# A change to a kernel

A Trainium2 kernel in raw Bass. Each change is traced through the code before it is run; then its result is given, and at the end why.

## The inputs

From the reference program:

~~~python
kernel_name = 'mk_perceiver_d2_seqx_r4_9c1bb4'
~~~

The reference program's inputs, by name, type and shape:

~~~text
x: float32 [1, 256, 512]
ctx_2048: float32 [1, 4096, 512]
mask_BxS2_bk0: bool [1, 4096]
L0_attn_wq: float32 [512, 512]
L0_attn_wk: float32 [512, 512]
L0_attn_wv: float32 [512, 512]
L0_attn_wo: float32 [512, 512]
L0_ffn_gate_w: float32 [32, 512]
L0_ffn_w11: float32 [32, 256, 512]
L0_ffn_w33: float32 [32, 256, 512]
L0_ffn_w22: float32 [32, 512, 256]
L0_ffn_sw1: float32 [512, 512]
L0_ffn_sw2: float32 [512, 512]
L0_ffn_sw3: float32 [512, 512]
L1_attn_Wq: float32 [2048, 512]
L1_attn_bq: float32 [2048]
L1_attn_Wk: float32 [512, 512]
L1_attn_bk: float32 [512]
L1_attn_Wv: float32 [512, 512]
L1_attn_bv: float32 [512]
L1_attn_Wo: float32 [512, 2048]
L1_attn_bo: float32 [512]
L1_attn_key_weights: float32 [32]
L1_ffn_gate_w: float32 [512, 8]
L1_ffn_w_gate: float32 [8, 512, 352]
L1_ffn_w_up: float32 [8, 512, 352]
L1_ffn_w_down: float32 [8, 352, 512]
L1_ffn_sw_gate: float32 [512, 704]
L1_ffn_sw_up: float32 [512, 704]
L1_ffn_sw_down: float32 [704, 512]
~~~

## The kernel

This version passes the check below. Parts that the changes do not touch are left out, as marked.

~~~python
from contextlib import ExitStack
import concourse.bass as bass
from concourse import mybir
F32 = mybir.dt.float32
BF16 = mybir.dt.bfloat16
F32R = mybir.dt.float32r
ALU = mybir.AluOpType
ACT = mybir.ActivationFunctionType
AX = mybir.AxisListType
P = 128
T = 256
TA = T // P
D = 512
DC = D // P
S2 = 4096
# ... lines 16 to 21 stand in the diff
XT = XS // P
XHA = P // XC
XSCALE = 0.25
KR = 3 * XC + 2
XK = XS // 2
# ... lines 27 to 33 left out
LAGP = 7
PVLAG = 2
TURN_UNIT = 4
TURN_AT = 2 * (XP + TURN_UNIT - LAGP)
S_BANKS = [4, 5, 7]
class Count:
    def __init__(self, sem):
        self.sem, self.n = sem, 0
    def inc(self, ins, by=1):
# ... lines 43 to 47 left out
class Area:
    def __init__(self, nc, lo, hi):
        self.nc, self.base, self.hi = nc, lo, hi
    def at(self, kib, name, shape, dt=F32):
        n = size(dt)
        for d in shape[1:]:
            n *= d
        assert self.base + kib * 1024 + n <= self.hi, (name, kib, n)
        self.end = kib + n / 1024
        return self.nc.alloc_sbuf_tensor_at(name, shape, dt, offset=self.base + int(kib * 1024))
# ... lines 58 to 66 left out
    def sem(name):
        return ctx.enter_context(nc.semaphore(name))
    g.sem = sem
    g.bank = ctx.enter_context(nc.psum_tensor("bank", [P, 8, 512], F32))
    g.ident = sb("ident", [P, P])
    g.identb = sb("identb", [P, P], BF16)
# ... lines 73 to 87 left out
    g.area = Area(nc, base, base + g.arena_size)
# ... lines 89 to 97 left out
def norm_dve(g, dve, k, link):
    nc = g.nc
    for a in range(TA):
        ins = nc.vector.bn_stats(g.stats[:, a, :], g.X[:, a, :])
    link(ins)
    for a in range(TA):
        ins = nc.vector.bn_aggr(g.mv[:, a, :], g.stats[:, a, :])
# ... lines 105 to 113 left out
    for a in range(TA):
        nc.vector.tensor_scalar(g.xn[:, a, :], g.X[:, a, :], g.mv[:, a, 0:1], g.rstd[:, a, :],
                                ALU.subtract, ALU.mult).then_inc(g.xn_ready, 1)
# ... lines 117 to 121 left out
def norm_turn_act(g, act, k):
    for a in range(TA):
        act.wait_ge(g.xn_turned, TA * (k - 1) + a + 1)
        g.nc.scalar.copy(g.xnT[:, :, a * P:a * P + P],
                         g.bank[:, 6 + a, :].rearrange("p (d t) -> p d t", d=DC)).then_inc(g.xnT_ready, 1)
# ... lines 127 to 132 left out
def cross_attention_0(g, x, ctx_rows, ctx_vt, first_loads):
    nc, sem, bank, ident, X, xn = g.nc, g.sem, g.bank, g.ident, g.X, g.xn
    dve_step = g.dve_step
    at = g.area.at
    kst = at(32, "kst", [P, 2, XK], F32R)
    qst = at(64, "qst", [P, XH, D], F32R)
# ... lines 139 to 148 left out
    identr = at(172.5, "identr", [P, P], F32R)
# ... lines 150 to 166 left out
    negmax_turned = sem("negmax_turned")
    negmax_stacked = sem("negmax_stacked")
# ... lines 169 to 181 left out
    with nc.Block() as block:
        @block.sync
        def _(sp):
# ... lines 185 to 191 left out
            def load_stack(h, half):
                if half == 0:
                    sp.wait_ge(split_stored, 16 * h + 16)
                if h >= 2:
                    sp.wait_ge(scores, XT * (h - 2) + XT // 2 * (half + 1))
                for row, part in K_ROWS:
                    keys = kscratch[h, part].rearrange("(c s) n -> c (s n)", c=XC)
                    for j in range(2):
                        lo = half * XK // 2
                        sp.dma_start(kst[64 * j + row:64 * j + row + XC, h % 2, lo:lo + XK // 2].bitcast(F32),
                                     keys[:, j * XK + lo:j * XK + lo + XK // 2]).then_inc([stack_lo, stack_hi][half][h % 2], 16)
            def load_q(h):
                for row, part in Q_ROWS:
                    for j in range(2):
                        sp.dma_start(qst[64 * j + row:64 * j + row + XC, h, :].bitcast(F32),
                                     qsplit[XC * (h % XHA):XC * (h % XHA) + XC, part, h // XHA, :].bitcast(F32)).then_inc(stack_lo[h % 2], 16)
# ... lines 208 to 237 left out
            sp.wait_ge(scores, XT * (XH - 1))
            sp.wait_ge(o_stored[0], 16 * XH // 2)
            sp.wait_ge(o_stored[1], 16 * (XH // 2 - 1))
            for h in range(XH - 1):
                load_nd(h)
            sp.wait_ge(o_copied, XH)
            sp.dma_start(oscratch[XH - 1], osb[:, 1, :]).then_inc(o_stored[1], 16)
            sp.wait_ge(o_stored[1], 16 * XH // 2)
            load_nd(XH - 1)
        @block.gpsimd
        def _(pool):
            for j in range(2):
                nc.gpsimd.memset(qst[64 * j + 32:64 * j + 34, 0, :].bitcast(F32), 0.0).then_inc(const_set, 1)
# ... lines 251 to 256 left out
            for j in range(2):
                nc.gpsimd.memset(kst[64 * j + 32:64 * j + 34, 0, 0:XK // 2].bitcast(F32), 1.0).then_inc(const_set, 1)
            pool.wait_ge(const_set, 4)
            def split(h):
# ... lines 261 to 265 left out
                nc.gpsimd.tensor_tensor(ksplit[:, 1, :], kraw[:, h % 2, :], ksplit[:, 0, :].bitcast(F32),
                                        ALU.subtract).then_inc(split_step, 1)
# ... lines 268 to 275 left out
            for j in range(2):
                nc.gpsimd.memset(kst[64 * j + 32:64 * j + 34, 0, XK // 2:XK].bitcast(F32), 1.0).then_inc(const_set, 1)
# ... lines 278 to 280 left out
            for j in range(2):
                nc.gpsimd.memset(kst[64 * j + 32:64 * j + 34, 1, :].bitcast(F32), 1.0).then_inc(const_set, 1)
            for j in range(2):
                nc.gpsimd.memset(qst[64 * j + 32:64 * j + 34, 1:XH, :].bitcast(F32), 0.0).then_inc(const_set, 1)
            pool.wait_ge(const_set, 10)
            nc.gpsimd.tensor_copy(identr[:, :], ident[:, :]).then_inc(g.ident_ready, 1)
            pool.wait_ge(g.ident_ready, 3)
            nc.gpsimd.tensor_copy(g.identb[:, :], ident[:, :]).then_inc(g.ident_ready, 1)
# ... lines 289 to 294 left out
            for h in range(XH):
# ... lines 296 to 301 left out
                nc.gpsimd.tensor_tensor(nsplit[:, :, 33:98:64], both, nsplit[:, :, 32:97:64].bitcast(F32),
                                        ALU.subtract).then_inc(nsplit_step, 1)
# ... lines 304 to 308 left out
        def _(dve):
            def link(ins):
                dve.wait_ge(dve_step.sem, dve_step.inc(ins))
            dve.wait_ge(x_loaded, 16)
            norm_dve(g, dve, 0, link)
            for a in range(TA):
                dve.wait_ge(g.xn_ready, a + 1)
                nc.vector.tensor_copy(qsplit[:, 0, a], xn[:, a, :]).then_inc(qsplit_ready, 1)
                dve.wait_ge(qsplit_ready, 2 * a + 1)
                nc.vector.tensor_tensor(qsplit[:, 1, a], xn[:, a, :], qsplit[:, 0, a].bitcast(F32), ALU.subtract).then_inc(qsplit_ready, 1)
            for h in range(XH):
                for r in range(XP):
                    dve.wait_ge(pre_scores, XP * h + r + 1)
                    nc.vector.tensor_reduce(pm[:, h % 2, r % 4, r // 4:r // 4 + 1], bank[:, 2 * (r % 2):2 * (r % 2) + 2, :],
                                            AX.XY, ALU.max).then_inc(pre_reduced, 1)
                dve.wait_ge(pre_reduced, XP * (h + 1))
                nc.vector.tensor_reduce(negmax[:, h % 2, :], pm[:, h % 2], AX.X, ALU.max, negate=True).then_inc(negmax_ready, 1)
            for a in range(TA):
                dve.wait_ge(nd_loaded[a], 16 * XHA)
                for q in range(1, 4):
                    link(nc.vector.tensor_tensor(nd[a][:, 0], nd[a][:, 0], nd[a][:, q], ALU.add))
                link(nc.vector.reciprocal(nd[a][:, 1, 1, :], nd[a][:, 0, 1, :]))
                link(nc.vector.tensor_tensor(nd[a][:, 0, 0, :], nd[a][:, 0, 0, :], nd[a][:, 1, 1, :], ALU.mult))
                nc.vector.tensor_tensor(X[:, a, :], X[:, a, :], nd[a][:, 0, 0, :], ALU.add).then_inc(x_final, 1)
            dve.wait_ge(x_final, TA)
        @block.scalar
        def _(act):
            def copy_o(h):
                act.wait_ge(pv_done, XG * (h + 1))
                if h >= 2:
                    act.wait_ge(o_stored[h % 2], h // 2 * 16)
                nc.scalar.copy(osb[:, h % 2, :], bank[:, 6, :]).then_inc(o_copied, 1)
            def stack_negmax(h):
                act.wait_ge(negmax_turned, h + 1)
                for j in range(2):
                    rows = slice(64 * j + 32, 64 * j + 34)
                    nc.scalar.copy(qst[rows, h, :], bank[rows, s_bank(h - 1, TURN_AT), :]).then_inc(negmax_stacked, 1)
            act.wait_ge(kraw_loaded[0], 16)
            nc.scalar.copy(ksplit[:, 0, :], kraw[:, 0, :]).then_inc(split_step, 1)
            norm_act(g, act, 0)
            for row, part in Q_ROWS:
                act.wait_ge(qsplit_ready, part + 1)
                for j in range(2):
                    nc.scalar.dma_start(qst[64 * j + row:64 * j + row + XC, 0, :].bitcast(F32),
                                        qsplit[0:XC, part, 0, :].bitcast(F32)).then_inc(stack_lo[0], 16)
            stack_negmax(0)
            for h in range(XH):
                for n in range(XT):
                    if n == TURN_AT and h < XH - 1:
                        stack_negmax(h + 1)
                    act.wait_ge(scores, XT * h + n + 1)
                    if n % 4 == 0 and not (h == 0 and n < PR):
                        act.wait_ge(pv_done, XG * h + n // 4 + 1 - PR // 4)
                    nc.scalar.activation(probs[:, (XT * h + n) % PR, :], bank[:, s_bank(h, place(n)), :], ACT.Exp,
                                         scale=XSCALE).then_inc(probs_ready, 1)
                    if n == 4 and h > 0:
                        copy_o(h - 1)
            copy_o(XH - 1)
        @block.tensor
        def _(pe):
# ... lines 369 to 391 left out
            def score(h, n):
# ... lines 393 to 399 left out
                nc.tensor.matmul(bank[:, s_bank(h, slot), :], kst[64 * j:64 * j + KR, h % 2, m * P:m * P + P],
                                 qst[64 * j:64 * j + KR, h, :], start=True, stop=True).then_inc(scores, 1)
            def pv(h, q, half):
                cols = slice(D // 2 * half, D // 2 * half + D // 2)
                if half == 0:
# ... lines 405 to 409 left out
                for e in range(4):
                    n = 4 * q + e
                    ins = nc.tensor.matmul(bank[32 * e:32 * e + 32, 6, cols], vext[:, h % 2, chunk(n), :], probs[:, (XT * h + n) % PR, cols],
                                           start=q == 0 and half == 0, stop=q == XG - 1 and half == 1)
                if half == 1:
                    ins.then_inc(pv_done, 1)
            def late_score(h, n):
                s = n - 2 * LAGP
                if 0 <= s < XT and h < XH:
# ... lines 419 to 421 left out
            def late_values(h, i):
                q, half = divmod(i - LAGP - 1 - PVLAG, 2)
                if 0 <= q and h < XH:
                    pv(h, q, half)
                elif q < 0 and h > 0:
                    pv(h - 1, XG + q, half)
# ... lines 428 to 434 stand in the diff
            pe.wait_ge(const_set, 12)
            pe.wait_ge(g.ident_ready, 3)
            for h in range(XH):
                for i in range(XP):
                    if i == TURN_UNIT:
                        turn(h)
                    for e in range(2):
# ... lines 442 to 458 stand in the diff
    jobs = [("k", 0, a) for a in range(TA)] + [("v", 0, a) for a in range(TA)]
    jobs += [("q", c, a) for c in range(NQ // 512) for a in range(TA)]
    at = lambda kib, what, shape: area_at(kib, f"{name}_{what}", shape)
# ... lines 462 to 466 left out
    qT = at(kib + 20, "qT", [P, q_tiles, T])
    kT = at(2 * kib + 20, "kT", [P, 4, T])
    soft = at(2 * kib + 24, "soft", [P, SR, 3 * P])
# ... lines 470 to 476 stand in the diff
    rden = g.rden
    proj_done = sem(name + "_proj_done")
    rot_step = Count(sem(name + "_rot_step"))
# ... lines 480 to 493 left out
    wo_hi = sem(name + "_wo_hi")
    wo_lo = sem(name + "_wo_lo")
    out_done = sem(name + "_out_done")
    rot_jobs = [j for j, (kind, c, a) in enumerate(jobs) if kind != "v"]
    v_jobs = [j for j, (kind, c, a) in enumerate(jobs) if kind == "v"]
    with nc.Block() as block:
        @block.sync
        def _(sp):
            first_loads(sp)
            if later_loads:
                sp.wait_ge(proj_done, len(jobs))
                later_loads(sp)
        @block.tensor
        def _(pe):
            norm_turn_pe(g, pe, k)
            pe.wait_ge(g.xnT_ready, TA * k)
            for s, n in loaded:
                pe.wait_ge(s, n)
            def project(j):
                kind, c, a = jobs[j]
                if j >= 4:
                    if jobs[j - 4][0] == "v":
# ... lines 516 to 518 left out
                for d in range(DC):
                    ins = nc.tensor.matmul(bank[:, j % 4, :], g.xnT[:, d, a * P:a * P + P],
                                           w[kind][:, d, 512 * c:512 * c + 512], start=d == 0, stop=d == DC - 1)
                ins.then_inc(proj_done, 1)
            def turn(r):
                kind, c, a = jobs[rot_jobs[r]]
                pe.wait_ge(rotated, r + 1)
                if r >= 2:
                    pe.wait_ge(turn_copied, r - 1)
                src = (ktok if kind == "k" else qtok)[:, a, 512 * c:512 * c + 512]
# ... lines 529 to 534 stand in the diff
                while r < len(rot_jobs) and rot_jobs[r] <= j - 2:
                    turn(r)
# ... lines 537 to 543 stand in the diff
                    pe.wait_ge(maxed, 2 * n - 2)
                b, r0, q, kt = bank[:, n % 2, :], dk * (n % per), n // per, kv_tile_of(n)
                nc.tensor.matmul(b[:, 0:P], qT[r0:r0 + dk, q, 0:P], kT[r0:r0 + dk, kt, 0:P], start=True, stop=True)
                nc.tensor.matmul(b[:, P:3 * P], qT[r0:r0 + dk, q, P:T], kT[r0:r0 + dk, kt, :],
                                 start=True, stop=True).then_inc(s_ready, 1)
            def turn_probs(n):
# ... lines 550 to 552 left out
                for f in range(3):
                    ins = nc.tensor.transpose(bank[:, 2 + n % 2, f * P:f * P + P], soft[:, n % SR, f * P:f * P + P], g.ident[:, :])
                ins.then_inc(p_turned, 1)
            def values(n):
                pe.wait_ge(pt_copied, n + 1)
                q, r0, v0 = n // per, dk * (n % per), v_col_of(n)
                if n % per == 0 and q >= 2:
                    pe.wait_ge(ao_lo, q - 1)
                b = bank[r0:r0 + dk, 4 + q % 2, :]
# ... lines 562 to 571 stand in the diff
                    keep_busy()
                if 0 <= n - SR + 1 < heads:
                    turn_probs(n - SR + 1)
# ... lines 575 to 581 stand in the diff
                        pe.wait_ge(ao_lo, q_tiles if q else q_tiles - 1)
                    cols = slice(a * P, a * P + P)
                    for n, (l, r) in enumerate(((aohi, wo_high), (aolo, wo_high), (aohi, wo_rest))):
                        ins = nc.tensor.matmul(bank[:, 6 + a, :], l[:, q, cols], r[:, q, :],
                                               start=q == 0 and n == 0, stop=q == q_tiles - 1 and n == 2)
                ins.then_inc(out_done, 1)
        @block.vector
        def _(dve):
# ... lines 590 to 592 left out
            def rotate(r):
                kind, c, a = jobs[rot_jobs[r]]
                j = rot_jobs[r]
                dve.wait_ge(proj_done, j + 1)
# ... lines 597 to 602 left out
                cos = tab[:, a, 0, :].unsqueeze(1).to_broadcast([P, 512 // dk, dk])
# ... lines 604 to 625 left out
            for r in range(len(rot_jobs)):
                rotate(r)
                if r == 1:
                    for a in range(TA):
                        j = v_jobs[a]
                        dve.wait_ge(proj_done, j + 1)
# ... lines 632 to 635 left out
            def mask_max(n):
                dve.wait_ge(s_ready, n + 1)
                if n >= SR:
                    dve.wait_ge(p_turned, n - SR + 1)
                if n >= 2:
                    dve.wait_ge(exp_done, 2 * n - 2)
                for a, cols in enumerate((slice(0, P), slice(P, 3 * P))):
                    nc.vector.tensor_tensor_reduce(soft[:, n % SR, cols], bank[:, n % 2, cols], g.causal[:, cols], -1.0, HIGHEST,
                                                   ALU.add, ALU.min, nmax[:, n % 2, a:a + 1]).then_inc(maxed, 1)
            def invert(n):
# ... lines 646 to 648 left out
                nc.vector.tensor_scalar(soft[:, n % SR, 0:P], soft[:, n % SR, 0:P], rden[:, n % 2, 0:1], None, ALU.mult)
                nc.vector.tensor_scalar(soft[:, n % SR, P:3 * P], soft[:, n % SR, P:3 * P], rden[:, n % 2, 1:2], None,
                                        ALU.mult).then_inc(normed, 1)
            def rest_ao(q):
# ... lines 653 to 658 stand in the diff
                if 0 <= n - 1 < heads:
# ... lines 660 to 682 stand in the diff
            norm_turn_act(g, act, k)
            for r in range(len(rot_jobs)):
                kind, c, a = jobs[rot_jobs[r]]
                act.wait_ge(turned, r + 1)
                dst = kT if kind == "k" else qT
                nc.scalar.copy(dst[:, 4 * c:4 * c + 4, a * P:a * P + P],
                               bank[:, 4 + r % 2, :].rearrange("p (f t) -> p f t", f=4)).then_inc(turn_copied, 1)
            def exps(n):
                act.wait_ge(maxed, 2 * n + 2)
                if n >= 2:
                    act.wait_ge(inverted, n - 1)
                for a, cols in enumerate((slice(0, P), slice(P, 3 * P))):
                    nc.scalar.activation(soft[:, n % SR, cols], soft[:, n % SR, cols], ACT.Exp, scale=-1.0, bias=nmax[:, n % 2, a:a + 1],
                                         accum_out=denom[:, n % 2, a:a + 1]).then_inc(exp_done, 1)
            def copy_turned(n):
                act.wait_ge(p_turned, n + 1)
                if n >= 2:
                    act.wait_ge(pv_done, n - 1)
                nc.scalar.copy(turned_sb[:, n % 2, :], bank[:, 2 + n % 2, 0:3 * P]).then_inc(pt_copied, 1)
# ... lines 702 to 724 stand in the diff
    ahi = at(parts_at + 6, "ahi", [P, 4, T], F32R)
    alo = at(parts_at + 10, "alo", [P, 4, T], F32R)
    xhi = at(parts_at + 14, "xhi", [P, DC, T], F32R)
    xlo = at(parts_at + 18, "xlo", [P, DC, T], F32R)
    gates = Gates()
    gates.z = at(parts_at + 22, "z", [P, TA, E])
    gates.s = at(parts_at + 22.25, "s", [P, TA, E])
    gates.c = at(parts_at + 22.5, "c", [P, TA, E])
    gates.t = at(parts_at + 22.75, "t", [P, TA, E])
    gates.r = at(parts_at + 23, "r", [P, TA, E])
    gates.g8 = at(parts_at + 23.25, "g8", [P, TA, 8])
    gates.m = at(parts_at + 23.375, "m", [P, TA, 8])
    gates.one = at(parts_at + 23.5, "one", [P, TA, 1])
    gates.gt = at(0, "gt", [P, TA, E])
    gates.eq = at(0.25, "eq", [P, TA, E])
    gates.pre = at(0.5, "pre", [P, TA, E])
    gates.m8 = at(0.75, "m8", [P, TA, 8])
    cT = at(parts_at + 23.625, "cT", [E, T])
    cscratch = nc.dram_tensor(name + "_cscratch", [E, T], F32, kind="Internal").ap()
# ... lines 744 to 747 left out
    c_turned = sem(name + "_c_turned")
    c_copied = sem(name + "_c_copied")
    c_stored = sem(name + "_c_stored")
    c_first = sem(name + "_c_first")
# ... lines 752 to 759 stand in the diff
    act_made = sem(name + "_act_made")
    act_hi = sem(name + "_act_hi")
    act_ready = sem(name + "_act_ready")
    down_done = sem(name + "_down_done")
    def over_units(eng, step):
        for n in range(2):
            for j in range(U):
                step(n, n, j)
        for n in range(2, 6):
            for j in range(U):
                step(n, n % 4, j)
        if E > 8:
            with eng.Fori(1, E // 4 - 1) as i:
                for s in range(2, 6):
                    for j in range(U):
                        step(i * 4 + s, s % 4, j)
        for n in range(N - 4, N):
            for j in range(U):
                step(n, n % 4, j)
    def place(s, j):
        return (U * s + j) % 4
    def later(n, s, j, d):
        q, jj = divmod(j + d, U)
        if isinstance(n, int) and n + q >= N:
            return None
        return n + q, (s + q) % 4, jj
    def cut_high(act, n, s, j):
        if j == 0:
            act.wait_ge(raw_loaded[s % 2], (n - s % 2) * 8 + 16)
        if not (isinstance(n, int) and n < R):
            act.wait_ge(down_done, (n - R) * U + (j + 1))
        nc.scalar.copy(hi[s % R][:, j, :], raw[s % 2][:, j, :]).then_inc(w_hi, 1)
    def cut_rest(dve, n, s, j):
        dve.wait_ge(w_hi, n * U + (j + 1))
        nc.vector.tensor_tensor(lo[s % R][:, j, :], raw[s % 2][:, j, :], hi[s % R][:, j, :].bitcast(F32),
                                ALU.subtract).then_inc(w_lo, 1)
    with nc.Block() as block:
# ... lines 797 to 804 left out
        def _(sp):
            first_loads(sp)
            for n in range(2, N):
                if n == 4:
                    spread_c(sp)
                sp.wait_ge(w_lo, U * (n - 1))
                sp.dma_start(raw[n % 2][:, :, :].rearrange("p u w -> p (u w)"), wall[n]).then_inc(raw_loaded[n % 2], 16)
            if later_loads:
                later_loads(sp)
        @block.tensor
        def _(pe):
# ... lines 816 to 825 left out
            def down(n, s, j, last=False):
# ... lines 827 to 830 left out
                for a in range(TA):
                    for p, (l, w) in enumerate(((ahi, hi[s % R]), (alo, hi[s % R]), (ahi, lo[s % R]))):
                        ins = nc.tensor.matmul(bank[:, 4 + a, :], l[0:r, b, a * P:a * P + P], w[0:r, j, dn:dn + D],
                                               start=isinstance(n, int) and n == 0 and j == 0 and p == 0, stop=last and p == 2,
                                               skip_group_check=True)
                ins.then_inc(down_done, 1)
            def step(n, s, j):
                b, u, r = place(s, j), n * U + j, rows[j]
                pe.wait_ge(w_lo, u + 1)
                if not (isinstance(n, int) and u < 4):
                    pe.wait_ge(act_made, u - 3)
                for m in range(2):
                    for d in range(DC):
                        c = (m * DC + d) * P
                        for p, (w, xs) in enumerate(((hi[s % R], xhi), (hi[s % R], xlo), (lo[s % R], xhi))):
                            ins = nc.tensor.matmul(bank[0:r, b, m * T:m * T + T], w[:, j, c:c + r], xs[:, d, :],
                                                   start=d == 0 and p == 0, stop=d == DC - 1 and p == 2)
                ins.then_inc(gu_ready, 1)
                if isinstance(n, int) and u == AHEAD - 2:
                    pe.wait_ge(c_ready, 1)
                    for a in range(TA):
                        ins = nc.tensor.transpose(bank[0:E, 7, a * P:a * P + P], gates.c[:, a, :], g.ident[:, :])
# ... lines 853 to 855 left out
                elif not (isinstance(n, int) and n == 0):
                    down(n - 1, (s - 1) % 4, U - 2 + j)
            over_units(pe, step)
            down(N - 1, (N - 1) % 4, U - 2)
# ... lines 860 to 871 stand in the diff
            else:
                act.wait_ge(z_ready, 1)
                nc.scalar.activation(gates.s[:, :, :], bank[:, 6, 0:TA * E].rearrange("p (a e) -> p a e", a=TA), ACT.Exp,
                                     scale=-1.0).then_inc(gate_exp, 1)
            def step(n, s, j):
                b, u, r = place(s, j), n * U + j, rows[j]
                act.wait_ge(gu_ready, u + 1)
                if not (isinstance(n, int) and u < 4):
                    act.wait_ge(act_made, u - 3)
                nc.scalar.activation(silu[0:r, b, :], bank[0:r, b, 0:T], ACT.Silu).then_inc(silu_ready, 1)
                act.wait_ge(act_made, u + 1)
                if not (isinstance(n, int) and u < 4):
                    act.wait_ge(down_done, u - 3)
                nc.scalar.copy(ahi[0:r, b, :], acts[0:r, b % 2, :]).then_inc(act_hi, 1)
                if later(n, s, j, AHEAD):
                    cut_high(act, *later(n, s, j, AHEAD))
            over_units(act, step)
        @block.vector
        def _(dve):
# ... lines 891 to 899 stand in the diff
                dve.wait_ge(z_ready, 1)
                if choose == "softmax":
                    link(nc.vector.tensor_copy(G.z[:, :, :], bank[:, 6, 0:TA * E].rearrange("p (a e) -> p a e", a=TA)))
                    link(nc.vector.tensor_reduce(G.one[:, :, :], G.z[:, :, :], AX.X, ALU.max))
                    nc.vector.tensor_tensor(G.t[:, :, :], G.z[:, :, :], G.one[:, :, :].to_broadcast([P, TA, E]),
                                            ALU.subtract).then_inc(gate_in, 1)
# ... lines 906 to 908 left out
                    link(nc.vector.tensor_tensor(G.s[:, :, :], G.s[:, :, :], G.one[:, :, :].to_broadcast([P, TA, E]), ALU.mult))
                else:
                    dve.wait_ge(gate_exp, 1)
                    link(nc.vector.tensor_copy(G.z[:, :, :], bank[:, 6, 0:TA * E].rearrange("p (a e) -> p a e", a=TA)))
                    link(nc.vector.tensor_scalar(G.s[:, :, :], G.s[:, :, :], 1.0, None, ALU.add))
                    link(nc.vector.reciprocal(G.s[:, :, :], G.s[:, :, :]))
                def keep_top(out, val, n, top):
# ... lines 916 to 918 left out
                    least = G.m8[:, :, top - 1:top].to_broadcast([P, TA, n])
# ... lines 920 to 924 left out
                    link(nc.vector.tensor_tensor(pre, pre, G.one[:, :, :].to_broadcast([P, TA, n]), ALU.add))
# ... lines 926 to 928 left out
                if choose == "softmax":
                    keep_top(G.r[:, :, :], G.z, E, 2)
                    nc.vector.tensor_tensor(G.c[:, :, :], G.s[:, :, :], G.r[:, :, :], ALU.mult).then_inc(c_ready, 1)
                else:
# ... lines 933 to 935 left out
                    link(nc.vector.tensor_scalar(G.g8[:, :, :], G.m[:, :, :], 1.0, 1e30, ALU.subtract, ALU.mult))
                    for op, row in ((ALU.mult, G.m), (ALU.add, G.g8)):
                        for a in range(TA):
                            link(nc.vector.tensor_tensor(z4[:, a], z4[:, a], row[:, a, :].unsqueeze(2).to_broadcast([P, 8, 4]), op))
                    keep_top(G.r[:, :, :], G.z, E, 6)
# ... lines 941 to 943 left out
                    link(nc.vector.tensor_tensor(G.c[:, :, :], G.c[:, :, :], G.one[:, :, :].to_broadcast([P, TA, E]), ALU.mult))
# ... lines 945 to 947 left out
            nc.vector.tensor_copy(cT[:, :], bank[0:E, 7, 0:T]).then_inc(c_copied, 1)
            def step(n, s, j):
                b, u, r = place(s, j), n * U + j, rows[j]
                shared = isinstance(n, int) and n < 2
                dve.wait_ge(silu_ready, u + 1)
                if not shared:
                    c = cb[0:r, bass.ds(n - 2, 1), :].rearrange("p e t -> p (e t)")
                    nc.vector.tensor_tensor(silu[0:r, b, :], silu[0:r, b, :], c, ALU.mult).then_inc(weighted, 1)
                    dve.wait_ge(weighted, u - (2 * U - 1))
# ... lines 957 to 963 stand in the diff
                    dve.wait_ge(down_done, u - 3)
                nc.vector.tensor_tensor(alo[0:r, b, :], acts[0:r, b % 2, :], ahi[0:r, b, :].bitcast(F32),
                                        ALU.subtract).then_inc(act_ready, 1)
                if isinstance(n, int) and n == 1 and j == U - 1:
                    dve.wait_ge(c_first, 16)
                if isinstance(n, int) and n == 5 and j == U - 1:
                    dve.wait_ge(c_spread, 16)
            over_units(dve, step)
            dve.wait_ge(down_done, U * N)
            for a in range(TA):
                link(nc.vector.tensor_tensor(X[:, a, :], X[:, a, :], bank[:, 4 + a, :], ALU.add))
def cross_attention_1(g, k, ctxT, ctxT_loaded, ctx_chunks, mask, first_loads, later_loads):
    nc, sem, bank, X = g.nc, g.sem, g.bank, g.X
    at = g.area.at
    M = S2
    MC = M // 512
    MI = M // T
    MP = 4
# ... lines 982 to 984 left out
    xhi = at(52, "x1_xhi", [P, DC, T], F32R)
    xlo = at(56, "x1_xlo", [P, DC, T], F32R)
# ... lines 987 to 1005 left out
    w_hi = sem("x1_w_hi")
    w_lo = sem("x1_w_lo")
# ... lines 1008 to 1017 left out
    with nc.Block() as block:
        @block.sync
        def _(sp):
            sp.dma_start(mask8[:, :], mask.partition_broadcast(P)).then_inc(mask_loaded, 16)
            first_loads(sp)
            for c in range(MC):
                if c in (4, 5):
                    sp.wait_ge(s_ready, TA * (c - 4) + TA)
                if c == 6:
                    sp.wait_ge(s_masked, TA * MC)
                sp.dma_start(nat[c][:, :, :], ctx_chunks[c]).then_inc(nat_loaded[c], 16)
            later_loads(sp)
        @block.tensor
        def _(pe):
            norm_turn_pe(g, pe, k)
            pe.wait_ge(x_lo, 1)
            for c in range(MC):
                pe.wait_ge(w_lo, c + 1)
# ... lines 1036 to 1053 left out
            def read(i):
                c = i // 2
                pe.wait_ge(p_lo, i + 1)
                if i % 2 == 0:
                    pe.wait_ge(w_lo, MC + c + 1)
                for t in range(2):
                    m = 2 * i + t
                    for a in range(TA):
                        cols = slice(a * P, a * P + P)
# ... lines 1063 to 1072 left out
        def _(dve):
            def link(ins):
                dve.wait_ge(g.dve_step.sem, g.dve_step.inc(ins))
            def cut_rest(c):
                x, rest, _ = chunk(c)
                dve.wait_ge(w_hi, c + 1)
                nc.vector.tensor_tensor(rest[:, :, :], x[:, :, :], whi[c % 2][:, :, :].bitcast(F32),
                                        ALU.subtract).then_inc(w_lo, 1)
# ... lines 1081 to 1083 left out
            nc.vector.tensor_tensor(xlo[:, :, :], g.xnT[:, :, :], xhi[:, :, :].bitcast(F32), ALU.subtract).then_inc(x_lo, 1)
# ... lines 1085 to 1101 left out
            for i in range(MI):
                dve.wait_ge(p_hi, i + 1)
                nc.vector.tensor_tensor(plo[:, i % 4].rearrange("p t n -> p (t n)"), bank[:, 4 + i % 2, :],
                                        phi[:, i % 4].rearrange("p t n -> p (t n)").bitcast(F32), ALU.subtract).then_inc(p_lo, 1)
# ... lines 1106 to 1117 left out
        def _(act):
            def cut_high(c):
                x, _, loaded = chunk(c)
                act.wait_ge(loaded, 16)
                if 2 <= c < MC + 2:
                    act.wait_ge(s_ready, TA * (c - 1))
                elif c >= MC + 2:
                    act.wait_ge(pv_done, 2 * (c - MC - 1))
                nc.scalar.copy(whi[c % 2][:, :, :], x[:, :, :]).then_inc(w_hi, 1)
            def exps(q):
                for a in range(TA):
                    cols = slice(q * M // MP, (q + 1) * M // MP)
                    nc.scalar.activation(pr[:, a, cols], pr[:, a, cols], ACT.Exp, scale=SC, bias=nmx[:, a:a + 1],
                                         accum_out=sums[:, a, q:q + 1]).then_inc(exp_done, 1)
            norm_act(g, act, k)
            cut_high(0)
            norm_turn_act(g, act, k)
            act.wait_ge(g.xnT_ready, TA * k)
            nc.scalar.copy(xhi[:, :, :], g.xnT[:, :, :]).then_inc(x_hi, 1)
            for c in range(1, MC + 1):
                cut_high(c)
            act.wait_ge(maxed, 1)
            exps(0)
            for i in range(MI):
                act.wait_ge(p_turned, i + 1)
                if i >= 4:
                    act.wait_ge(pv_done, i - 3)
                nc.scalar.copy(phi[:, i % 4].rearrange("p t n -> p (t n)"), bank[:, 4 + i % 2, :]).then_inc(p_hi, 1)
                if i == 0:
                    cut_high(MC + 1)
                    exps(1)
                elif i % 2 and 3 <= i < MI - 1:
                    cut_high(MC + (i + 1) // 2)
                if i in (3, 6):
                    exps(2 + i // 6)
H0, K0 = 16, 32
H1, K1, KV1 = 32, 64, 8
E0, I0 = 32, 256
E1, I1 = 8, 352
BIAS = 512 + 512 + 2048 + D
def perceiver(nc, ins, out):
    with ExitStack() as ctx:
        g = setup(nc, ctx)
        sem, at = g.sem, g.area.at
# ... lines 1162 to 1172 left out
        w_attn0_loaded = sem("w_attn0_loaded")
        raw0 = [at(kib, f"raw0_{s}", [P, I0 // P, 2 * DC * P + D]) for s, kib in enumerate((156, 168))]
        raw0_loaded = [sem(f"raw0_loaded{s}") for s in range(2)]
# ... lines 1176 to 1189 left out
        def loads_a(sp, part):
            sp.dma_start(w_attn0[:, part], ins["w_attn0"][:, part]).then_inc(w_attn0_loaded, 16)
            if part:
# ... lines 1193 to 1197 left out
        def loads_b(sp):
            for n in range(2):
                sp.dma_start(raw0[n][:, :, :].rearrange("p u w -> p (u w)"), ins["wall0"][n]).then_inc(raw0_loaded[n], 16)
# ... lines 1201 to 1210 left out
            sp.dma_start(bias1[:, :], ins["bias1"].partition_broadcast(P)).then_inc(bias1_loaded, 16)
            sp.dma_start(wo1[:, :, :], ins["wo1"]).then_inc(wo1_loaded, 16)
            load_raw1(sp, 0)
# ... lines 1214 to 1227 stand in the diff
                   {"q": wq1, "k": wk1, "v": wv1, "o": wo1},
                   at(94, "wo1_high", [P, 16, D], F32R), at(130, "wo1_rest", [P, 16, D], F32R), {"q": table1[:, 0], "k": table1[:, 1]}, kw1,
                   {"k": b[:, 0:512], "v": b[:, 512:1024], "q": b[:, 1024:3072], "o": b[:, 3072:]},
# ... lines 1231 to 1237 stand in the diff
            def _(sp):
                sp.dma_start(out.rearrange("(a p) d -> p a d", p=P), g.X[:, :, :]).then_inc(out_stored, 16)
                sp.wait_ge(out_stored, 16)
def kernel(**inputs):
# ... lines 1242 to 1263 left out
    def all_experts(gate, up, down, width):
        n, U = gate.shape[0], -(-width // P)
        out = np.zeros((n, P, U, 2 * DC * P + D), down.dtype)
        for m, w in enumerate((gate, up)):
            wide = np.zeros((n, D, U * P), w.dtype)
# ... lines 1269 to 1308 left out
    ins = {n: nc.dram_tensor(n, a.shape, mybir.dt.from_np(a.dtype), kind="ExternalInput").ap() for n, a in arrays.items()}
# ... lines 1310 to 1313 left out
~~~

## The check

Each version is built for the chip and then run in the instruction-level simulator with its race detector on. The run must end, and the outputs must be finite and agree with the reference within bounds. A version can fail by a data race, a semaphore race, a deadlock, NaN or inf, wrong values, a read of memory that it has not written, or a refusal by the build. The simulator fills memory that was never written with NaN and refuses most reads of bytes that still belong to an earlier tile.

## Change 1, to the kernel above

~~~diff
--- before.py
+++ after.py
@@ -16,6 +16,7 @@
 EPS = 1e-5
 HIGHEST = 3.4e38
 SR = 3
+WU = 2 * DC * P + D
 XH = 16
 XC = T // XH
 XS = S2 * D // T
@@ -428,7 +429,9 @@
             def keep_busy(i):
                 if i == 0:
                     pe.wait_ge(pre_reduced, XP * XH)
-                nc.tensor.matmul(bank[:, i % 4, :], identr[:, :], identr[:, :].unsqueeze(1).to_broadcast([P, 4, P]), start=True, stop=True)
+                for j in range(2):
+                    nc.tensor.matmul(bank[:, 2 * (i // 2 % 2) + j, :], qst[64 * j:64 * j + KR, XH - 1, 0:P],
+                                     kst[64 * j:64 * j + KR, (XH - 1) % 2, 0:512], start=True, stop=True)
             for r in range(XP):
                 for j in (1, 0):
                     pre(0, r, j)
@@ -442,17 +445,17 @@
                         late_score(h, 2 * i + e)
                         if h < XH - 1:
                             pre(h + 1, i, 1 - e)
-                    if h == XH - 1:
+                    if h == XH - 1 and i % 2 == 0:
                         keep_busy(i)
                     late_values(h, i)
             for i in range(LAGP + 1 + PVLAG):
                 for e in range(2):
                     late_score(XH, 2 * i + e)
-                if i < LAGP:
+                if i < LAGP and i % 2 == 0:
                     keep_busy(XP + i)
                 late_values(XH, i)
 def self_attention(g, k, name, heads, dk, q_tiles, kv_tile_of, v_col_of, pairs, w, wo_high, wo_rest, table, kw, bias, area_at,
-                   loaded, wo_loaded, first_loads, later_loads):
+                   loaded, wo_loaded, first_loads, later_loads, ahead=None):
     nc, sem, bank, X = g.nc, g.sem, g.bank, g.X
     per = P // dk
     NQ = q_tiles * P
@@ -470,7 +473,7 @@
     turned_sb = rot[:, 0:2].rearrange("p a b n -> p (a b n)")[:, 0:2 * 3 * P].rearrange("p (r n) -> p r n", r=2)
     aohi = area_at(0, f"{name}_aohi", [P, q_tiles, T], F32R)
     aolo = area_at(kib + 20, f"{name}_aolo", [P, q_tiles, T], F32R)
-    OC = q_tiles // 4
+    tile_heads = heads // q_tiles
     small = g.small
     nmax = small[:, 0:2]
     denom = small[:, 2:4]
@@ -529,6 +532,10 @@
                 for f in range(4):
                     ins = nc.tensor.transpose(bank[:, 4 + r % 2, f * P:f * P + P], src[:, f * P:f * P + P], g.ident[:, :])
                 ins.then_inc(turned, 1)
+            def keep_busy(times=2):
+                wide = g.identb[:, :].unsqueeze(1).to_broadcast([P, 4, P])
+                for i in range(times):
+                    nc.tensor.matmul(bank[:, 7, :], g.identb[:, :], wide, start=True, stop=True)
             r = 0
             for j in range(len(jobs)):
                 project(j)
@@ -537,7 +544,9 @@
                     r += 1
             for r in range(r, len(rot_jobs)):
                 turn(r)
+                keep_busy(6)
             pe.wait_ge(turn_copied, len(rot_jobs))
+            keep_busy(4)
             pe.wait_ge(v_copied, TA)
             def scores(n):
                 if n >= 2:
@@ -562,10 +571,6 @@
                 nc.tensor.matmul(b[:, 0:T], vtok[:, 0, v0:v0 + dk], turned_sb[:, n % 2, 0:T], start=True, stop=False)
                 nc.tensor.matmul(b[:, P:T], vtok[:, 1, v0:v0 + dk], turned_sb[:, n % 2, T:3 * P],
                                  start=False, stop=True).then_inc(pv_done, 1)
-            def keep_busy():
-                wide = g.identb[:, :].unsqueeze(1).to_broadcast([P, 4, P])
-                for i in range(2):
-                    nc.tensor.matmul(bank[:, 7, :], g.identb[:, :], wide, start=True, stop=True)
             for n in range(heads + SR):
                 if n < heads:
                     scores(n)
@@ -575,7 +580,7 @@
                     keep_busy()
                 if 0 <= n - SR < heads:
                     values(n - SR)
-            pe.wait_ge(wo_lo, OC)
+            pe.wait_ge(wo_lo, q_tiles)
             for a in range(TA):
                 for q in range(q_tiles):
                     if a == 0 and q in (0, q_tiles - 1):
@@ -653,6 +658,19 @@
                 dve.wait_ge(ao_hi, q + 1)
                 nc.vector.tensor_tensor(aolo[:, q, :], bank[:, 4 + q % 2, 0:T], aohi[:, q, :].bitcast(F32),
                                         ALU.subtract).then_inc(ao_lo, 1)
+            def rest_ahead(piece):
+                rings, raw, _ = ahead
+                (k, j), half = divmod(piece // 2, 2), piece % 2
+                cols = slice(WU // 2 * half, WU // 2 * half + WU // 2)
+                dve.wait_ge(rings.w_hi, piece // 2 + 1)
+                ins = nc.vector.tensor_tensor(rings.lo[k][:, j, cols], raw[k][:, j, cols], rings.hi[k][:, j, cols].bitcast(F32),
+                                              ALU.subtract)
+                if half == 1:
+                    ins.then_inc(rings.w_lo, 1)
+            def rest_wo(q):
+                dve.wait_ge(wo_hi, q + 1)
+                nc.vector.tensor_tensor(wo_rest[:, q, :], w["o"][:, q, :], wo_high[:, q, :].bitcast(F32),
+                                        ALU.subtract).then_inc(wo_lo, 1)
             for n in range(heads + SR + 2):
                 if n < heads:
                     mask_max(n)
@@ -660,23 +678,16 @@
                     invert(n - 1)
                 if 0 <= n - SR - 1 < heads and (n - SR - 1) % per == per - 1:
                     rest_ao((n - SR - 1) // per)
+                if 0 <= n - SR < heads and (n - SR) % tile_heads == 0:
+                    rest_wo((n - SR) // tile_heads)
+                if ahead and n >= 4 and n % 4 < 2 and n < heads + 2:
+                    rest_ahead(2 * (n // 4 - 1) + n % 4)
             if bias is not None:
                 for a in range(TA):
                     link(nc.vector.tensor_tensor(X[:, a, :], X[:, a, :], bias["o"], ALU.add))
             for a in range(TA):
                 dve.wait_ge(out_done, a + 1)
                 link(nc.vector.tensor_tensor(X[:, a, :], X[:, a, :], bank[:, 6 + a, :], ALU.add))
-        @block.gpsimd
-        def _(pool):
-            for s, n in wo_loaded:
-                pool.wait_ge(s, n)
-            pool.wait_ge(proj_done, len(jobs))
-            for c in range(OC):
-                part = slice(4 * c, 4 * c + 4)
-                nc.gpsimd.tensor_copy(wo_high[:, part, :], w["o"][:, part, :]).then_inc(wo_hi, 1)
-                pool.wait_ge(wo_hi, c + 1)
-                nc.gpsimd.tensor_tensor(wo_rest[:, part, :], w["o"][:, part, :], wo_high[:, part, :].bitcast(F32),
-                                        ALU.subtract).then_inc(wo_lo, 1)
         @block.scalar
         def _(act):
             norm_act(g, act, k)
@@ -702,23 +713,42 @@
             def high_ao(q):
                 act.wait_ge(pv_done, per * q + per)
                 nc.scalar.copy(aohi[:, q, :], bank[:, 4 + q % 2, 0:T]).then_inc(ao_hi, 1)
+            def high_ahead(piece):
+                rings, raw, raw_loaded = ahead
+                (k, j), half = divmod(piece // 2, 2), piece % 2
+                cols = slice(WU // 2 * half, WU // 2 * half + WU // 2)
+                act.wait_ge(raw_loaded[k], 16)
+                ins = nc.scalar.copy(rings.hi[k][:, j, cols], raw[k][:, j, cols])
+                if half == 1:
+                    ins.then_inc(rings.w_hi, 1)
+            for s, n in wo_loaded:
+                act.wait_ge(s, n)
             for n in range(heads + SR + 1):
                 if n < heads:
                     exps(n)
+                    if n % tile_heads == 0:
+                        nc.scalar.copy(wo_high[:, n // tile_heads, :], w["o"][:, n // tile_heads, :]).then_inc(wo_hi, 1)
+                    if ahead and n % 2 == 1:
+                        high_ahead(n // 2)
                 if 0 <= n - SR + 1 < heads:
                     copy_turned(n - SR + 1)
                 if 0 <= n - SR < heads and (n - SR) % per == per - 1:
                     high_ao((n - SR) // per)
-def experts(g, k, name, E, width, choose, gate_w, gate_loaded, raw, raw_loaded, wall, cb, parts_at, hi_at, lo_at, AHEAD,
+class Rings:
+    def __init__(self, g, name, width, hi_at, lo_at):
+        U = -(-width // P)
+        self.hi = [g.area.at(s, f"{name}_hi{n}", [P, U, WU], F32R) for n, s in enumerate(hi_at)]
+        self.lo = [g.area.at(s, f"{name}_lo{n}", [P, U, WU], F32R) for n, s in enumerate(lo_at)]
+        self.w_hi = g.sem(name + "_w_hi")
+        self.w_lo = g.sem(name + "_w_lo")
+def experts(g, k, name, E, width, choose, gate_w, gate_loaded, raw, raw_loaded, wall, cb, parts_at, rings, AHEAD, DONE,
             first_loads, later_loads):
     nc, sem, bank, X = g.nc, g.sem, g.bank, g.X
     rows = [min(P, width - u * P) for u in range(-(-width // P))]
     U = len(rows)
     N = E + 2
-    WU = 2 * DC * P + D
     at = lambda kib, what, shape, dt=F32: g.area.at(kib, f"{name}_{what}", shape, dt)
-    hi = [at(s, f"hi{n}", [P, U, WU], F32R) for n, s in enumerate(hi_at)]
-    lo = [at(s, f"lo{n}", [P, U, WU], F32R) for n, s in enumerate(lo_at)]
+    hi, lo, w_hi, w_lo = rings.hi, rings.lo, rings.w_hi, rings.w_lo
     R = len(hi)
     silu = at(parts_at, "silu", [P, 4, T])
     acts = at(parts_at + 4, "acts", [P, 2, T])
@@ -752,8 +782,6 @@
     c_spread = sem(name + "_c_spread")
     x_hi = sem(name + "_x_hi")
     x_lo = sem(name + "_x_lo")
-    w_hi = sem(name + "_w_hi")
-    w_lo = sem(name + "_w_lo")
     gu_ready = sem(name + "_gu_ready")
     silu_ready = sem(name + "_silu_ready")
     weighted = sem(name + "_weighted")
@@ -860,12 +888,16 @@
             down(N - 1, (N - 1) % 4, U - 1, last=True)
         @block.scalar
         def _(act):
-            for d in range(AHEAD):
+            for d in range(DONE, min(DONE + 1, AHEAD)):
                 cut_high(act, *later(0, 0, 0, d))
             norm_act(g, act, k)
+            for d in range(DONE + 1, min(DONE + 2, AHEAD)):
+                cut_high(act, *later(0, 0, 0, d))
             norm_turn_act(g, act, k)
             act.wait_ge(g.xnT_ready, TA * k)
             nc.scalar.copy(xhi[:, :, :], g.xnT[:, :, :]).then_inc(x_hi, 1)
+            for d in range(DONE + 2, AHEAD):
+                cut_high(act, *later(0, 0, 0, d))
             if choose == "softmax":
                 act.wait_ge(gate_in, 1)
                 nc.scalar.activation(gates.s[:, :, :], gates.t[:, :, :], ACT.Exp).then_inc(gate_exp, 1)
@@ -891,9 +923,11 @@
             def link(ins):
                 dve.wait_ge(g.dve_step.sem, g.dve_step.inc(ins))
             norm_dve(g, dve, k, link)
+            for d in range(DONE, min(DONE + 1, AHEAD - 1)):
+                cut_rest(dve, *later(0, 0, 0, d))
             dve.wait_ge(x_hi, 1)
             nc.vector.tensor_tensor(xlo[:, :, :], g.xnT[:, :, :], xhi[:, :, :].bitcast(F32), ALU.subtract).then_inc(x_lo, 1)
-            for d in range(AHEAD - 1):
+            for d in range(DONE + 1, AHEAD - 1):
                 cut_rest(dve, *later(0, 0, 0, d))
             G = gates
             def gate():
@@ -957,7 +991,7 @@
                 if not (isinstance(n, int) and u < 2):
                     dve.wait_ge(act_hi, u - 1)
                 nc.vector.tensor_tensor(acts[0:r, b % 2, :], silu[0:r, b, :], bank[0:r, b, T:2 * T], ALU.mult).then_inc(act_made, 1)
-                if later(n, s, j, AHEAD - 1):
+                if later(n, s, j, AHEAD - 1) and not (isinstance(n, int) and u + AHEAD - 1 < DONE):
                     cut_rest(dve, *later(n, s, j, AHEAD - 1))
                 dve.wait_ge(act_hi, u + 1)
                 if not (isinstance(n, int) and u < 4):
@@ -1214,14 +1248,16 @@
         def later_e(sp):
             load_raw1(sp, 1)
         smalls = (small_loaded, 16 * 7)
+        rings0 = Rings(g, "e0", I0, (69, 81, 93, 57), (105, 117, 129, 141))
         cross_attention_0(g, ins["x"], ins["ctx_rows"], ins["ctx_vt"], loads_a)
         self_attention(g, 1, "a0", H0, K0, 4, lambda n: n // 4, lambda n: K0 * n, True,
                    {"q": w_attn0[:, 0], "k": w_attn0[:, 1], "v": w_attn0[:, 2], "o": w_attn0[:, 3]},
                    at(0, "wo0_high", [P, 4, D], F32R), at(24, "wo0_rest", [P, 4, D], F32R),
                    {"q": table0[:, 0], "k": table0[:, 1]}, None, None, lambda kib, n, s, dt=F32: at(32 + kib, n, s, dt),
-                   [smalls, (w_attn0_loaded, 64)], [(w_attn0_loaded, 64)], loads_b, None)
+                   [smalls, (w_attn0_loaded, 64)], [(w_attn0_loaded, 64)], loads_b, None,
+                   (rings0, raw0, raw0_loaded))
         experts(g, 2, "e0", E0, I0, "sigmoid", gate0, [smalls], raw0, raw0_loaded, ins["wall0"], cb0, 32,
-                (57, 69, 81, 93), (105, 117, 129, 141), 4, lambda sp: None, None)
+                rings0, 4, 4, lambda sp: None, None)
         cross_attention_1(g, 3, ctxT, ctxT_loaded, ins["ctx_chunks"], ins["mask"], first_d, loads_d)
         b = bias1[:, :]
         self_attention(g, 4, "a1", H1, K1, 16, lambda n: n // 8, lambda n: K1 * (2 * (n // 8) + n % 2), False,
@@ -1231,7 +1267,7 @@
                    lambda kib, n, s, dt=F32: at(kib, n, s, dt), [smalls, (bias1_loaded, 16), (qkv1_loaded, 48)],
                    [(wo1_loaded, 16)], loads_e, later_e)
         experts(g, 5, "e1", E1, I1, "softmax", gate1, [smalls], raw1, raw1_loaded, ins["wall1"], cb1, 8,
-                (33, 51), (94, 112), 3, lambda sp: None, None)
+                Rings(g, "e1", I1, (33, 51), (94, 112)), 3, 0, lambda sp: None, None)
         out_stored = sem("out_stored")
         with nc.Block() as block:
             @block.sync
~~~

### Trace

1. Hunks, in diff order.
 - `WU` becomes a module constant (1536).
 - cross_attention_0 `keep_busy`: the operands become `qst[64*j:64*j+KR, XH-1, 0:P]` and `kst[..., (XH-1)%2, 0:512]`, into banks 0 to 3. It is issued only for even i.
 - self_attention: new `ahead` argument; `OC` becomes `tile_heads`; `keep_busy` moves up with bursts of 6 and 4 into bank 7; the final wait becomes `wo_lo >= q_tiles`.
 - Vector gains `rest_ahead` and `rest_wo`. The gpsimd block goes. Scalar gains `high_ahead`, the `wo_high` copies and the `wo_loaded` waits.
 - `Rings` owns hi, lo, `w_hi`, `w_lo`. `experts` takes `rings` and `DONE`, and its cut loops are split.
 - perceiver builds `rings0` with hi at (69, 81, 93, 57) and passes DONE 4 or 0.

2. Sizes for the first block. XC = 256/16 = 16, so KR = 50. XS = 4096*512/256 = 8192. The indices of `pm` (r % 4 query tiles, r // 4 key groups of two banks) put XP at 4*8 = 32. The score loop uses XT = 64, two scores per unit, which agrees. (XH-1)%2 = 1. TURN_AT = 2*(32+4-7) = 58. For each j, `qst` partitions 64j to 64j+49 are read, and these include 64j+32 and 64j+33.

3. Are banks 0 to 3 free for the new `keep_busy`? Vector reads them in the `pre_reduced` reductions, and i == 0 waits `pre_reduced >= XP*XH`, all 512 of them. Scores use S_BANKS 4, 5, 7 and values bank 6. The banks are 2*(i//2 % 2)+j, so i = 0 gives 0, 1 and i = 2 gives 2, 3. Nothing else touches them at h = 15, and that wait closes the bank question.

4. Who writes the bytes that the new operands read? The stack rows of head 15 come from DMAs, and `pre(15, ...)` has read them in loop h = 14. The reductions counted by `pre_reduced` follow those matmuls. The rows at +32 and +33 of `qst` first hold zeros from the pool memset, covered by `pe.wait_ge(const_set, 12)`. They have a second writer on ScalarE: `nc.scalar.copy(qst[rows, h, :], bank[rows, s_bank(h - 1, TURN_AT), :]).then_inc(negmax_stacked, 1)` with `rows = slice(64*j+32, 64*j+34)`.

5. When does that write happen for head 15? ScalarE calls `stack_negmax(15)` in its h = 14 loop at n = 58, after the exp of n = 57. It waits `negmax_turned >= 16`. On the PE, `turn(h)` runs at `i == TURN_UNIT`, so `turn(15)` is at h = 15, i = 4. `keep_busy(0)` and `keep_busy(2)` precede it on the PE queue. The Trainium skill states under its TensorE page that matmuls start and complete in program order, so those two reads end before the turn signals. They are safe.

6. Can `keep_busy(4)` overlap the copy? At h = 15, i = 4 the PE order is `turn(15)`, then `late_score(15, 8)` and `late_score(15, 9)`, then `keep_busy(4)`. With s = 8-14 = -6 and -5, these two are scores n = 58 and 59 of head 14. The turn takes slot 58 of the rotation, so they fall in slots 59 and 60. With three score banks, those slots reuse the banks of slots 56 and 57, and so need the exps of n = 56 and n = 57. Both exps precede `stack_negmax(15)` on ScalarE. Such waits therefore do not cover the copy.

7. Which wait would cover it? Slot 61 (n = 60, at i = 5) reuses the turn's bank and must follow the copy, and score(15, 0), at i = 7, must follow it for its operand. Both come after `keep_busy(4)`. The score waits at lines 393 to 399 are not printed; only an early wait there that reaches the copy, such as a negmax wait, would order the pair, and nothing printed needs one at n = 58. In the other direction, the copy needs only the turn's semaphore, which is raised before `keep_busy(4)` issues. So the PE reads `qst[32:34, 15, 0:128]` (and 96:98) while ScalarE may write the same bytes. No printed line orders them. `keep_busy(6)` comes after n = 60's necessary wait.

8. Did the old operand have this exposure? It read `identr`, written once by pool and covered by `ident_ready`; the hazard arrives with this hunk. The values go to unused banks, so numbers are unharmed, but the access pair is still a conflict.

9. Does the weight split ahead count out? For a0, heads = 16. `high_ahead` runs at odd n, pieces 0 to 7. `rest_ahead` runs at n = 4, 5, 8, 9, 12, 13, 16, 17: 2*(4//4-1)+0 = 0 up to 2*3+1 = 7. Each side signals on odd pieces, four increments. Piece 0's `w_hi >= 1` needs ScalarE at n = 3, and Vector at n = 4 can wait for that without a cycle. In experts, DONE = AHEAD = 4: the opening loops are empty; Vector's step u = 0 would cut unit 3 and 3 < 4 skips it; u = 1 cuts unit 4, while ScalarE at u = 0 cuts high 4. The counts agree.

10. Are `wo_high` and `wo_rest` produced in time? ScalarE waits on `wo_loaded` and copies tile q at n = q*tile_heads. Vector's `rest_wo(q)` comes three trips later behind `wo_hi >= q+1`. For a1, tile_heads = 32/16 = 2, so q = 15 falls at n = 33, inside range(37). PE waits `wo_lo >= 16`. The removed pool wait on `proj_done` is replaced by `exps(0)`, which follows `maxed`, hence `s_ready`, hence all projections.

11. Does moved `keep_busy` meet a reader of bank 7? The normalised input is turned through banks 6 and 7, and `pe.wait_ge(g.xnT_ready, TA * k)` precedes projection. The output matmuls in bank 7 are on the same queue. It closes there. Ring space: each ring is 2*1536*4 = 12 KiB; 69 to 81 and 81 to 93 do not collide. `soft` has 4.5 KiB, but its base depends on an unprinted `kib`, so no total can be formed.

12. Forecast: the later hunks count out on the printed lines. The first fault met should be `keep_busy(4)` at h = 15 reading `qst` rows that `stack_negmax(15)` writes, with no ordering between PE and ScalarE. It rests on the unprinted score waits holding no earlier wait that reaches the copy. The race detector should report it.

Verdict before the run: it fails with a data race (chance of passing: 22 in 100).

### Result

The version failed with a data race.

~~~text
RaceCondition: Single-core race (core 0)
READ(qst_78) without proper synchronization with prior op WRITE(qst_78) which is Activation instruction #1008, but this READ is only synchronized with Activation instructions through #1007.
Prior Instruction I-4171 : ACT TensorCopy wait:S[negmax_turned]>=16 out=[dt.float32r@qst_78_set+269824:[[8192, 2], [1, 512]]] in=[dt.float32@bank_set+134656:[[4096, 2], [1, 512]]]  update:S[negmax_stacked]++1
Current Instruction I-10124 :  PE Matmult out=[dt.float32@bank_set:[[4096, 128], [1, 512]]] in=[dt.float32r@kst_77_set+4096:[[8192, 50], [1, 512]], dt.float32r@qst_78_set+7680:[[8192, 50], [1, 128]]] start_tensor_calc=True stop_tensor_calc=True tile_size=(64, 128) tile_position=(0, 0) 
~~~

## Trying a fix

Steps 4 to 7 found it. `qst_78_set+7680` is 15*512, head `XH - 1`. The ACT copy waiting `negmax_turned` >= 16 is `stack_negmax(15)`, #1008. The PE Matmult into bank 0 with tile position (0, 0) matches `keep_busy(4)`, ordered only through #1007. Reading keys on both sides removes that overlap.

~~~diff
--- before.py
+++ after.py
@@ -431,5 +431,5 @@
                     pe.wait_ge(pre_reduced, XP * XH)
                 for j in range(2):
-                    nc.tensor.matmul(bank[:, 2 * (i // 2 % 2) + j, :], qst[64 * j:64 * j + KR, XH - 1, 0:P],
+                    nc.tensor.matmul(bank[:, 2 * (i // 2 % 2) + j, :], kst[64 * j:64 * j + KR, (XH - 1) % 2, 0:P],
                                      kst[64 * j:64 * j + KR, (XH - 1) % 2, 0:512], start=True, stop=True)
             for r in range(XP):
~~~

The stationary operand becomes the first 128 columns of the moving one, in slot 1 of `kst`. The last loads of these columns and its rows of ones precede `pre(15, ...)`, and no printed line writes it while head 15 is scored. `KR`, dtype, banks and count stay. An earlier `qst` head might meet the early `load_nd` transfers, whose addresses are left out. The main remaining risk is a hidden second fault, such as the a0 rings overlapping a live tile. Chance of passing: 83 in 100.

The patched version passed the check.

The pass confirms that the `qst` read was the fault and that no second one stood behind it for this check, ring space included; the patched version was not run on a chip. The patch cures: the pair of accesses is gone, with no wait added and the filler count kept. It gives up only queries as the fixed operand. That the last loads of these columns of slot 1 precede `pre(15, ...)` leans on left-out waits. No other printed filler needs the same mending.

## Why change 1 failed

The message shows the rule: a read and another engine's write of the same bytes must be ordered one way or the other, whether or not the product is used. The first two filler calls at head 15 are ordered before the copy through `turn(15)`; the third comes after the turn, so it needed a wait that reaches the copy. Before the change `keep_busy` read `identr`, written once and covered by `pe.wait_ge(g.ident_ready, 3)`.

On a chip (not run) the products land in banks 0 to 3, which only later `start=True` matmuls reuse, so by the code only the checker objects.

The trace in hindsight. The forecast was right, by the right pair. Steps 5 to 7 decided it, and they hold: the turn comes before the third filler call, and nothing printed makes that call wait for the copy. Steps 6 and 7 inferred the unprinted waits of `score` from slot reuse; "through #1007" settles that doubt, since no earlier wait reached the copy. Step 11 left the ring space open for want of `kib`; the patched version keeps those addresses and passed, so that is settled for the simulator. The counts of steps 9 and 10 are supported by the same pass, though no run tested those hunks alone.

To carry over. When a filler matmul is given live operands, list every later writer of each row it reads, including a small constant or max row patched in by another engine, and find the wait that orders each call with that write.
